# A change to a kernel

A Trainium2 kernel in raw Bass. Each change is traced through the code before it is run; then its result is given, and at the end why.

## The inputs

From the reference program:

~~~python
kernel_name = 'mk_pixart_seq_d2_seqx_r8_73e909'
~~~

The reference program's inputs, by name, type and shape:

~~~text
x: float32 [2, 512, 128]
ctx_1024: float32 [2, 77, 128]
cond_1024: float32 [2, 128]
L0_xcond_ln1_g: float32 [128]
L0_xcond_ln1_b: float32 [128]
L0_xcond_aff1_w: float32 [128, 256]
L0_xcond_aff1_b: float32 [256]
L0_xcond_ln2_g: float32 [128]
L0_xcond_ln2_b: float32 [128]
L0_xcond_aff2_w: float32 [128, 256]
L0_xcond_aff2_b: float32 [256]
L0_xcond_sa_qw: float32 [128, 128]
L0_xcond_sa_qb: float32 [128]
L0_xcond_sa_kw: float32 [128, 128]
L0_xcond_sa_kb: float32 [128]
L0_xcond_sa_vw: float32 [128, 128]
L0_xcond_sa_vb: float32 [128]
L0_xcond_sa_ow: float32 [128, 128]
L0_xcond_sa_ob: float32 [128]
L0_xcond_ca_qw: float32 [128, 128]
L0_xcond_ca_qb: float32 [128]
L0_xcond_ca_kw: float32 [128, 128]
L0_xcond_ca_kb: float32 [128]
L0_xcond_ca_vw: float32 [128, 128]
L0_xcond_ca_vb: float32 [128]
L0_xcond_ca_ow: float32 [128, 128]
L0_xcond_ca_ob: float32 [128]
L0_xcond_ffn_w1: float32 [128, 512]
L0_xcond_ffn_b1: float32 [512]
L0_xcond_ffn_w2: float32 [512, 128]
L0_xcond_ffn_b2: float32 [128]
L1_xcond_ln_gamma: float32 [128]
L1_xcond_ln_beta: float32 [128]
L1_xcond_Wq: float32 [128, 128]
L1_xcond_Wk: float32 [128, 128]
L1_xcond_Wv: float32 [128, 128]
L1_xcond_router_W: float32 [384, 3]
L1_xcond_router_b: float32 [3]
L1_xcond_e_w1: float32 [3, 384, 256]
L1_xcond_e_b1: float32 [3, 256]
L1_xcond_e_w2: float32 [3, 256, 128]
L1_xcond_e_b2: float32 [3, 128]
L1_xcond_gate_w1: float32 [384, 128]
L1_xcond_gate_b1: float32 [128]
L1_xcond_gate_w2: float32 [128, 128]
L1_xcond_gate_b2: float32 [128]
L1_xcond_out_w: float32 [128, 128]
L1_xcond_out_b: float32 [128]
~~~

## The kernel

This version passes the check below. Parts that the changes do not touch are left out, as marked.

~~~python
from contextlib import ExitStack
import concourse.bass as bass
from concourse import mybir
F32 = mybir.dt.float32
BF16 = mybir.dt.bfloat16
ALU = mybir.AluOpType
ACT = mybir.ActivationFunctionType
AX = mybir.AxisListType
B, L, D = 2, 512, 128
H, DH = 16, 8
LC = 77
DFF = 512
P = 128
# ... lines 14 to 19 stand in the diff
HEADS = 4
GROUPS = H // HEADS
PARTS = 3
Q_RUNS = [(0, 3), (1, 2), (2, 1)]
K_RUNS = [(None, 3), (None, 2), (None, 1)]
# ... lines 25 to 28 left out
VECTORS = [("ln1_g", 1), ("ln1_b", 1), ("aff1_b", 2), ("ln2_g", 1), ("ln2_b", 1), ("aff2_b", 2),
# ... lines 30 to 39 left out
def places(fields):
    at, out = 0, {}
# ... lines 42 to 45 left out
VEC_AT, _ = places(VECTORS)
EARLY_AT, EARLY_N = places(EARLY)
LATE_AT, LATE_N = places(LATE)
SELF, CROSS = 0, 1
TWO_ONES = 1 + 0x3F80 / 2 ** 23
EVENTS = (4 * QT, 4)
# ... lines 52 to 54 left out
def plan():
    steps = []
    units = [(kind, b, g) for kind in (SELF, CROSS) for b in range(B) for g in range(GROUPS)]
    rounds = [(u, kt) for u in units for kt in range(QT if u[0] == SELF else 1)]
    todo = [(u, e) for u in units for e in range(EVENTS[u[0]])]
    due = {}
    reach = 2 * GROUPS
    def maxima(last_unit):
        if todo and units.index(todo[0][0]) < last_unit:
            u, e = todo.pop(0)
            steps.append(("maxima", u, e))
            if e == EVENTS[u[0]] - 1:
# ... lines 67 to 72 stand in the diff
    for _ in range(WARM):
        maxima(2)
        steps.append(("warm",))
    for n, (unit, kt) in enumerate(rounds):
# ... lines 77 to 88 stand in the diff
            put(n + 2, 0, ("natural", kind, b, r))
            put(n + 2, 1, ("normalise", kind, b, r))
            if r == 1:
                put(n + 2, 5, ("turn", kind, b))
                put(n + 3, 2, ("project", kind, b))
                put(n + 3, 3, ("residual", kind, b))
                if kind == SELF:
                    put(n + 3, 6, ("queries", b))
                    put(n + 4, 1, ("rests", b))
                    put(n + 5, 6, ("reach", (3 + b) * GROUPS))
        for place, token in enumerate(ROUND):
            for step in due.pop((n, place), []):
                if step[0] == "reach":
                    reach = step[1]
                else:
# ... lines 104 to 119 stand in the diff
    for s in steps:
        k = s[0]
        out.append(seen.get(k, 0))
        seen[k] = out[-1] + 1
    return out
def block_program(nc, x_nat, x_T, early, late, router_b, e_b2, out_T):
    steps = plan()
    nth = counts(steps)
    TURNS = {"mrows": "mT_out", "natural": "o_out", "turn": "oT_out", "project": "x_out",
             "queries": "rest_qx"}
    bank_reader, before = [], None
    for st, n in zip(steps, nth):
        bank_reader.append(before)
        if st[0] in TURNS:
            before = (TURNS[st[0]], n + 1)
    event_at, ev = {}, 0
    for s in steps:
# ... lines 137 to 142 stand in the diff
    with ExitStack() as ctx:
        def sb(name, shape, dt=F32):
            return ctx.enter_context(nc.sbuf_tensor(name, shape, dt))
        def psum(name, shape, dt=F32):
            return ctx.enter_context(nc.psum_tensor(name, shape, dt))
# ... lines 148 to 150 left out
        xT = sb("xT", [P, B, L])
        w_early = sb("w_early", [P, EARLY_N])
        w_late = sb("w_late", [P, LATE_N])
        rb_row = sb("rb_row", [1, E])
        b2_rows = sb("b2_rows", [E, D])
        ident = sb("ident", [P, P])
        ident16 = sb("ident16", [P, P], BF16)
        ones_row = sb("ones_row", [1, P])
        pick = sb("pick", [E, E, P])
        half = sb("half", [P, B * QT])
        stats = sb("stats", [P, B * QT, 6])
        mv = sb("mv", [P, B * QT, 2])
        rstd = sb("rstd", [P, B * QT])
        aff = sb("aff", [P, 2, 2, B])
        lnA = sb("lnA", [P, 2, B])
        lnB = sb("lnB", [P, 2, B])
        normed = sb("normed", [P, B * QT, D])
        xnT = sb("xnT", [P, B, L])
# ... lines 169 to 176 left out
        VS = sb("VS", [P, B * QT, H, 32])
        VX = sb("VX", [LC, B, H, 32])
        PT = sb("PT", [P, 2, HEADS, L])
# ... lines 180 to 189 left out
        kfold = sb("kfold", [P, B * LC])
        v1 = sb("v1", [LC, B, D])
        hbias = sb("hbias", [P, E * RC + 1, B])
        rbias = sb("rbias", [P, B, E])
        hT = VS[:, :, :, :].rearrange("p (b a) h c -> p b (a h c)", b=B).rearrange("p b (f t) -> p b f t", t=L)
        s1 = sb("s1", [P, B, QT, LC])
        mx1 = sb("mx1", [P, B, QT])
        sum1 = sb("sum1", [P, B, QT])
        rec1 = sb("rec1", [P, B, QT])
        p1T = sb("p1T", [LC, B, L])
        evT = sb("evT", [P, B, L])
        lg = sb("lg", [P, B, QT, E])
        rmx = sb("rmx", [P, B, QT])
        rsum = sb("rsum", [P, B, QT])
        rrec = sb("rrec", [P, B, QT])
        prT = sb("prT", [E, B, L])
        eh = sb("eh", [P, B, E * RC + 1, L])
        rtT = PT[:, 0, 0:2, :]
        gT = PT[:, 0, 2:4, :]
        dT = PT[:, 1, 0:2, :]
        S = psum("S", [P, 2, 512])
        ST = psum("ST", [P, 4, 512])
        UP = psum("UP", [P, 512])
        MB = psum("MB", [P, 512])
        MB16 = MB[:, :].bitcast(BF16)
        def bank(b, i):
            n = 4 * b + i
# ... lines 217 to 222 stand in the diff
        def ve(name, i=0, n=1):
            at = EARLY_AT["vec"] + VEC_AT[name] + i
            return w_early[:, at:at + n]
        def we(name, i=0, n=D):
            at = EARLY_AT[name] + i * D
            return w_early[:, at:at + n]
        def wl(name, i=0, n=D):
            at = LATE_AT[name] + i * D
            return w_late[:, at:at + n]
# ... lines 232 to 248 left out
        def _(sp):
            sp.dma_start(xn[:, :, :], x_nat).then_inc(s["ld_x"], 16)
            sp.dma_start(w_early[:, :], early).then_inc(s["ld_early"], 16)
            sp.dma_start(w_late[:, :], late).then_inc(s["ld_late"], 16)
            sp.dma_start(xT[:, :, :], x_T).then_inc(s["ld_xT"], 16)
            sp.dma_start(rb_row[:, :], router_b).then_inc(s["ld_small"], 16)
            sp.dma_start(b2_rows[:, :], e_b2).then_inc(s["ld_small"], 16)
            def stack(scr, dense, runs, done):
                at = 0
                for first, times in runs:
# ... lines 259 to 262 left out
                    sp.dma_start(scr[at:at + times].rearrange("i p t -> p i t"), src).then_inc(done, 16)
# ... lines 264 to 302 left out
            for b in range(B):
                sp.wait_ge(s["y_out"], b + 1)
                sp.dma_start(out_T[b], dT[:, b, :]).then_inc(s["stored"], 16)
            sp.wait_ge(s["stored"], 16 * B)
        @block.gpsimd
        def _(pool):
            g = nc.gpsimd
            g.memset(ident[:, :], 0.0).then_inc(s["zeros_set"], 1)
            g.memset(ident16[:, :], 0.0).then_inc(s["zeros_set"], 1)
            g.memset(pick[:, :, :], 0.0).then_inc(s["zeros_set"], 1)
# ... lines 313 to 323 left out
            g.tensor_tensor(rstd[:, :], rstd[:, :], half[:, :], ALU.pow).then_inc(s["rstd_out"], 1)
# ... lines 325 to 331 left out
            for i, step in enumerate(steps):
                if step[0] == "split":
                    n = nth[i]
                    sl = n % RING
                    k, b, grp = step[1:]
                    pool.wait_ge(s["max_out"], event_at[(k, b, grp), EVENTS[k] - 1] + 1)
                    if n >= RING:
                        pool.wait_ge(s["mrows_ready"], n - RING + 1)
                    g.tensor_copy(mpart[:, sl, :, :, 0, :], negm[:, sl, :, :, :]).then_inc(s["mp1"], 1)
                    pool.wait_ge(s["mp1"], 2 * n + 1)
                    g.tensor_tensor(mrest[:, sl, :, :, :], negm[:, sl, :, :, :], mpart[:, sl, :, :, 0, :], ALU.subtract).then_inc(s["mp1"], 1)
                    pool.wait_ge(s["mp1"], 2 * n + 2)
# ... lines 344 to 353 stand in the diff
        def _(pe):
            mm = nc.tensor.matmul
            pe.wait_ge(s["consts"], 4)
            pe.wait_ge(s["ld_early"], 16)
            cond = ve("cond", 0, B)
            for i in range(2):
                last = mm(MB[:, B * i:B * i + B], we("aff1_w", i), cond, start=True, stop=True)
# ... lines 361 to 366 left out
            for b in range(B):
                pe.wait_ge(s[f"xnT_out{b}"], 1)
                mm(ST[:, 2 * b, :] if b else S[:, 0, :], we("sa_qw"), xnT[:, b, :], start=True, stop=True).then_inc(s["q_ready"], 1)
                mm(ST[:, 3, :] if b else S[:, 1, :], we("sa_kw"), xnT[:, b, :], start=True, stop=True).then_inc(s["k_ready"], 1)
# ... lines 371 to 379 left out
            mm(MB[:, B * LC:2 * B * LC], wl("Wk"), ctxT, start=True, stop=True).then_inc(s["ctx_ready"], 1)
# ... lines 381 to 387 left out
            at = B * LC
# ... lines 389 to 404 left out
            def maxima(unit, e):
                kind, b, g = unit
                n = event_at[unit, e]
                if n == 0:
                    pe.wait_ge(s["rest_q"], 1)
                    pe.wait_ge(s["rest_k"], 1)
                    pe.wait_ge(s["ones_set"], 8)
                if kind == SELF:
                    pe.wait_ge(s[f"strips_{b}"], 2 * STRIP_DMAS)
                else:
                    pe.wait_ge(s[f"strips_qx{b}"], STRIP_DMAS)
                    pe.wait_ge(s["strips_kx"], STRIP_DMAS)
                if n >= 2:
                    pe.wait_ge(s["max_out"], n - 1)
                p = e % 2
                r = slice(STRIP * p, STRIP * p + STACK)
                if kind == SELF:
                    i, jj = e // 4, e // 2 % 2
                    last = mm(S[:, n % 2, :], QS[r, b, 2 * g + jj, i * P:(i + 1) * P],
                              KS[r, b, 2 * g + jj, :], start=True, stop=True)
                else:
                    for t in range(2):
                        for jj in range(2):
                            q0 = (2 * (e // 2) + t) * P
                            last = mm(S[:, n % 2, (2 * t + jj) * LC:(2 * t + jj + 1) * LC],
                                      QX[r, b, 2 * g + jj, q0:q0 + P], KX[r, 2 * g + jj, b * LC:(b + 1) * LC],
                                      start=True, stop=True)
                last.then_inc(s["s_ready"], 1)
            def scores(unit, kt, n, jj):
                kind, b, g = unit
                if n == 0:
                    pe.wait_ge(s["rest_q"], B)
                    pe.wait_ge(s["rest_k"], B)
                    pe.wait_ge(s["small_out"], 1)
                    pe.wait_ge(s["v1_out"], 1)
                m = mrows_nth[unit]
# ... lines 441 to 446 stand in the diff
                        last = mm(ST[:, 2 * jj + p, :], KS[r, b, 2 * g + jj, kt * P:(kt + 1) * P],
                                  QS[r, b, 2 * g + jj, :], start=True, stop=True)
                    else:
                        last = mm(ST[0:LC, 2 * jj + p, :], KX[r, 2 * g + jj, b * LC:(b + 1) * LC],
                                  QX[r, b, 2 * g + jj, :], start=True, stop=True)
                last.then_inc(s["st_ready"], 1)
            def values(unit, kt, n):
                kind, b, g = unit
                nk = QT if kind == SELF else 1
                first = g % 2 == 0 and kt == 0
# ... lines 457 to 465 left out
                pe.wait_ge(s["exp_out"], 2 * n + 2)
# ... lines 467 to 475 left out
            for i, step in enumerate(steps):
# ... lines 477 to 507 left out
                elif kind == "turn":
                    pe.wait_ge(s["o_out"], 2 * nth[i] + 2)
                    for t in range(QT):
                        last = nc.tensor.transpose(MB[:, t * P:(t + 1) * P], O[:, t, :], ident[:, :])
                    last.then_inc(s["turn_ready"], 1)
                elif kind == "project":
                    pe.wait_ge(s["oT_out"], nth[i] + 1)
                    mm(MB[:, :], wl("sa_ow" if step[1] == SELF else "ca_ow"), OT[:, :], start=True, stop=True).then_inc(s["proj_ready"], 1)
                elif kind == "queries":
# ... lines 517 to 600 stand in the diff
            def first_part(ps, bias, dense, out_sem):
                a(dense, ps, ACT.Identity, bias=bias).then_inc(out_sem, 1)
            act.wait_ge(s["ld_early"], 16)
            act.wait_ge(s["aff_out"], 1)
            act.wait_ge(s["normT_ready"], 2)
            a(xnT[:, 1, :], ST[:, 1, :], ACT.Identity, bias=lnB[:, 0, 1:2], scale=lnA[:, 0, 1:2]).then_inc(s["xnT_out1"], 1)
            def values_out(b):
# ... lines 608 to 611 left out
                for sl in range(2):
                    nc.scalar.copy(dst[:, :, sl, :, 16 * sl:16 * sl + DH], src[:, :, sl, :, :]).then_inc(s["v_out"], 1)
# ... lines 614 to 620 left out
            nc.scalar.copy(kT1[:, :], MB[:, B * LC:2 * B * LC]).then_inc(s["kT1_out"], 1)
# ... lines 622 to 625 left out
            for sl in range(2):
                nc.scalar.copy(dst[:, :, sl, :, 16 * sl:16 * sl + DH], src[:, :, sl, :, :]).then_inc(s["vx_out"], 1)
            nc.scalar.copy(v1[:, :, :], ST[0:LC, 0, B * D:2 * B * D].rearrange("p (b d) -> p b d", b=B)).then_inc(s["v1_out"], 1)
# ... lines 629 to 632 left out
            for i, step in enumerate(steps):
                kind = step[0]
                if kind == "exps":
                    unit, kt, n, jj = step[1:]
# ... lines 637 to 640 left out
                    a(PT[0:rows, n % 2, 2 * jj:2 * jj + 2, :], ST[0:rows, 2 * jj:2 * jj + 2, :], ACT.Exp,
                      scale=SCALE).then_inc(s["exp_out"], 1)
                elif kind == "mrows":
# ... lines 644 to 647 left out
                    nc.scalar.copy(mT[:, n % 2, :], MB16[0:PARTS * HEADS, 0:L]).then_inc(s["mT_out"], 1)
                elif kind == "gather":
# ... lines 650 to 654 left out
                    nc.scalar.copy(U[:, n % 2, :], UP[:, :]).then_inc(s["u_out"], 1)
                elif kind == "turn":
                    act.wait_ge(s["turn_ready"], nth[i] + 1)
                    if nth[i]:
                        act.wait_ge(s["proj_ready"], nth[i])
                    nc.scalar.copy(OT[:, :], MB[:, :]).then_inc(s["oT_out"], 1)
                elif kind == "queries":
                    b = step[1]
# ... lines 663 to 697 stand in the diff
            dve.wait_ge(s["ld_x"], 16)
            for t in range(B * QT):
                v.bn_stats(stats[:, t, :], xn[:, t, :]).then_inc(s["bn_out"], 1)
            for t in range(B * QT):
                dve.wait_ge(s["bn_out"], t + 1)
                last = v.bn_aggr(mv[:, t, :], stats[:, t, :])
            last.then_inc(s["stats_out"], 1)
            dve.wait_ge(s["stats_out"], 1)
            v.tensor_scalar(rstd[:, :], mv[:, :, 1], EPS, None, ALU.add).then_inc(s["rstd_in"], 1)
# ... lines 707 to 709 left out
            for t in range(B * QT):
                v.tensor_scalar(normed[:, t, :], xn[:, t, :], mv[:, t, 0:1], rstd[:, t:t + 1],
                                ALU.subtract, ALU.mult).then_inc(s["normed_out"], 1)
            dve.wait_ge(s["normT_ready"], 1)
            dve.wait_ge(s["aff_out"], 1)
            v.tensor_scalar(xnT[:, 0, :], ST[:, 0, :], lnA[:, 0, 0:1], lnB[:, 0, 0:1], ALU.mult, ALU.add).then_inc(s["xnT_out0"], 1)
            def later_parts(ps, bias, dense, rem, n, outs):
                first, r, second, third = [s[x] for x in outs]
                dve.wait_ge(first, n)
                v.scalar_tensor_tensor(rem, ps, bias, dense[:, 0, :], ALU.add, ALU.subtract).then_inc(r, 1)
# ... lines 720 to 722 left out
                v.tensor_tensor(dense[:, 2, :], rem, dense[:, 1, :], ALU.subtract).then_inc(third, 1)
            Q_OUTS = ("q1_out", "rest_q", "q2_out", "q3_out")
            K_OUTS = ("k1_out", "rest_k", "k2_out", "k3_out")
            later_parts(S[:, 0, :], ve("sa_qb"), part[:, 0, :, :], rest[:, 0, :], 1, Q_OUTS)
            later_parts(S[:, 1, :], ve("sa_kb"), part[:, 1, :, :], rest[:, 1, :], 1, K_OUTS)
            later_parts(MB[:, 0:B * LC], ve("ca_kb"), partx[:, :, :], restx[:, :], 1,
                        ("kx1_out", "kx_rest", "kx2_out", "kx3_out"))
            dve.wait_ge(s["small_ready"], 1)
            v.tensor_copy(kfold[:, :], ST[:, 1, 0:B * LC]).then_inc(s["kfold_out"], 1)
            at = B * LC
            modulation(dve, v, s, aff, lnA, lnB, ST[:, 1, at:at + 2 * B], ve, 1, "aff2_b", "ln2_g", "ln2_b", s["aff_out"])
            at += 2 * B
# ... lines 735 to 741 stand in the diff
                v.tensor_tensor(hbias[:, NE - 1:NE, b], hp[:, NE - 1:NE, b], ve("gate_b1"), ALU.add)
            at += B * NE
            v.tensor_copy(rbias[:, :, :], ST[:, 1, at:at + B * E].rearrange("p (b e) -> p b e", b=B)).then_inc(s["small_out"], 1)
            later_parts(ST[:, 2, :], ve("sa_qb"), part[:, 0, :, :], rest[:, 0, :], 2, Q_OUTS)
            later_parts(ST[:, 3, :], ve("sa_kb"), part[:, 1, :, :], rest[:, 1, :], 2, K_OUTS)
            for i, step in enumerate(steps):
                kind = step[0]
                if kind == "maxima":
                    (k, b, g), e = step[1:]
# ... lines 751 to 753 left out
                    if k == SELF:
                        v.tensor_reduce(negm[:, slot, e // 4, e % 2, e // 2 % 2:e // 2 % 2 + 1], S[:, n % 2, :], AX.X,
                                        ALU.max, negate=True).then_inc(s["max_out"], 1)
                    else:
                        c = 2 * (e // 2)
                        v.tensor_reduce(negm[:, slot, c:c + 2, e % 2, :],
                                        S[:, n % 2, 0:4 * LC].rearrange("p (t jj k) -> p t jj k", t=2, jj=2), AX.X,
                                        ALU.max, negate=True).then_inc(s["max_out"], 1)
                elif kind == "normalise":
# ... lines 763 to 766 left out
                    v.reciprocal(rden[:, n % 2, :, :], MB[:, :].rearrange("p (t js c) -> p t js c", t=QT, c=16)[:, :, :, DH]).then_inc(s["rden_out"], 1)
# ... lines 768 to 776 left out
                elif kind == "residual":
                    k, b = step[1:]
                    n = nth[i]
                    dve.wait_ge(s["proj_ready"], n + 1)
                    if n == 0:
                        dve.wait_ge(s["ld_xT"], 16)
                    v.scalar_tensor_tensor(xT[:, b, :], MB[:, :], csa[:, k:k + 1], xT[:, b, :], ALU.add, ALU.add).then_inc(s["x_out"], 1)
                elif kind == "rests":
# ... lines 785 to 869 stand in the diff
    return wl("e_w1", (part * E + c // RC) * RC + c % RC)
def router_w(w_late, part):
    at = LATE_AT["router_W"] + part * E
    return w_late[:, at:at + E]
def last_round(steps, gather):
    _, kind, b, r = gather
    return max(s[3] for s in steps if s[0] == "values" and s[1] == (kind, b, 2 * r + 1))
def modulation(dve, v, s, aff, lnA, lnB, ps, ve, site, bias, g, bb, out_sem):
    for i in range(2):
        last = v.tensor_scalar(aff[:, site, i, :], ps[:, B * i:B * i + B], ve(bias, i), None, ALU.add)
    last.then_inc(s["mod_step"], 1)
    dve.wait_ge(s["mod_step"], 2 * site + 1)
    v.tensor_scalar(lnA[:, site, :], aff[:, site, 0, :], ve(g), None, ALU.mult)
    v.tensor_scalar(lnB[:, site, :], aff[:, site, 0, :], ve(bb), None, ALU.mult).then_inc(s["mod_step"], 1)
    dve.wait_ge(s["mod_step"], 2 * site + 2)
    v.tensor_tensor(lnB[:, site, :], lnB[:, site, :], aff[:, site, 1, :], ALU.add).then_inc(out_sem, 1)
def kernel(**inputs):
# ... lines 887 to 901 left out
    late = dict(a, ctxT=a["ctx_1024"].reshape(B * LC, D).T, WqT=a["Wq"].T, ffn_w2=wide(a["ffn_w2"]),
                router_W=wide(a["router_W"]), gate_w1=wide(a["gate_w1"]),
                e_w1=a["e_w1"].reshape(E, 3, P, RH).transpose(2, 1, 0, 3).reshape(P, -1),
                e_w2=wide(a["e_w2"].reshape(E * RH, D)))
# ... lines 906 to 920 left out
~~~

## The check

Each version is built for the chip and then run in the instruction-level simulator with its race detector on. The run must end, and the outputs must be finite and agree with the reference within bounds. A version can fail by a data race, a semaphore race, a deadlock, NaN or inf, wrong values, a read of memory that it has not written, or a refusal by the build. The simulator fills memory that was never written with NaN and refuses most reads of bytes that still belong to an earlier tile. The race detector takes semaphore waits and drains, with what follows from them, as order. Queue order serves between TensorE's matmuls and transposes, except in the row-tile case below; on another engine it does not order a compute instruction's write after an earlier compute instruction's read, whatever the distance. It also counts as data races, when nothing orders them, two engines on one PSUM bank and 32-partition quadrant, reads included; two matmuls from different row tiles of one tiling mode into one bank and quadrant; and two Pool instructions in which different Q7 cores both read or both write the same 16 partitions, the cores being counted from each operand's start partition. A wait on an engine's compute instruction covers its earlier compute instructions. Most reads of SBUF or PSUM bytes last written under another tensor's name are refused, padding included.

## Change 1, to the kernel above

~~~diff
--- before.py
+++ after.py
@@ -14,6 +14,8 @@
 QT = L // P
 E, RH = 3, 256
 RC = RH // P
+NE = E * RC + 1
+NF = DFF // P
 EPS = 1e-5
 SCALE = 1.0 / (DH ** 0.5)
 SCALE1 = D ** -0.5
@@ -67,6 +69,10 @@
                 steps.append(("split",) + u)
     def put(n, place, step):
         due.setdefault((n, place), []).append(step)
+    def flush():
+        for where in sorted(due):
+            steps.extend(due[where])
+        due.clear()
     for _ in range(EVENTS[SELF]):
         maxima(1)
     steps.append(("mrows",) + units[0])
@@ -77,12 +83,25 @@
         kind, b, g = unit
         at = units.index(unit)
         last = kt == (QT if kind == SELF else 1) - 1
+        if unit == (CROSS, 1, 0):
+            steps.append(("values",) + rounds[n - 1] + (n - 1,))
+            flush()
+            steps.append(("norm", 0, 0))
+            steps.append(("norm_back", 0, 0))
+            steps.append(("ffn1", 0))
+            for k in range(GROUPS):
+                for _ in range(EVENTS[CROSS]):
+                    maxima(len(units))
+            for k in range(GROUPS // 2):
+                steps.append(("mrows", CROSS, 1, k))
+            steps.append(("ffn2", 0))
+            for k in range(GROUPS // 2, GROUPS):
+                steps.append(("mrows", CROSS, 1, k))
+            steps.append(("norm", 1, 0))
         if kind == SELF and kt == 2 and units[at + 1][0] == SELF:
             put(n, 4, ("mrows",) + units[at + 1])
-        if kind == CROSS:
-            while todo and units.index(todo[0][0]) <= at:
-                maxima(at + 1)
-            steps.append(("mrows",) + unit)
+        if unit == (SELF, 1, GROUPS - 1):
+            put(n - 1, 4, ("mrows", CROSS, 0, kt))
         if last and g % 2 == 1:
             r = g // 2
             put(n + 1, 4, ("gather", kind, b, r))
@@ -104,16 +123,27 @@
                     steps.append(step)
             if token == "M":
                 maxima(reach)
-            elif token == "V" and n:
+            elif token == "V" and n and unit != (CROSS, 1, 0):
                 steps.append(("values",) + rounds[n - 1] + (n - 1,))
             elif token == "V":
-                steps.extend([("warm",)] * 2)
+                if n == 0:
+                    steps.extend([("warm",)] * 2)
             else:
                 steps.append(("scores", unit, kt, n, token))
                 steps.append(("exps", unit, kt, n, token))
+    steps.append(("norm_back", 1, 0))
     steps.append(("values",) + rounds[-1] + (len(rounds) - 1,))
-    for where in sorted(due):
-        steps.extend(due[where])
+    steps.append(("context", 0))
+    flush()
+    steps += [("context_probs", 0), ("norm", 0, 1), ("context_value", 0), ("router", 0)]
+    steps += [("hidden", 0, c) for c in range(2)]
+    steps += [("norm_back", 0, 1), ("router_probs", 0)]
+    steps += [("hidden", 0, c) for c in range(2, NE)]
+    steps += [("ffn1", 1), ("combine", 0), ("ffn2", 1), ("norm", 1, 1), ("out", 0), ("norm_back", 1, 1)]
+    steps += [("context", 1), ("context_probs", 1), ("context_value", 1), ("router", 1)]
+    steps += [("hidden", 1, c) for c in range(2)] + [("router_probs", 1)]
+    steps += [("hidden", 1, c) for c in range(2, NE)]
+    steps += [("combine", 1), ("out", 1)]
     return steps
 def counts(steps):
     seen, out = {}, []
@@ -137,6 +167,14 @@
         if s[0] == "maxima":
             event_at[s[1:]] = ev
             ev += 1
+    norm_nth = {s[1:]: nth[i] for i, s in enumerate(steps) if s[0] == "norm"}
+    residual_nth = {s[1:]: nth[i] for i, s in enumerate(steps) if s[0] == "residual"}
+    nback_nth = {}
+    for s in steps:
+        if s[0] == "norm_back":
+            nback_nth[s[1:]] = s[1] + 1
+    ROUNDS = sum(s[0] == "scores" for s in steps) // 2
+    CROSS_1 = ROUNDS - GROUPS
     split_nth = {s[1:]: nth[i] for i, s in enumerate(steps) if s[0] == "split"}
     mrows_nth = {s[1:]: nth[i] for i, s in enumerate(steps) if s[0] == "mrows"}
     queries_nth = {s[1]: nth[i] for i, s in enumerate(steps) if s[0] == "queries"}
@@ -217,6 +255,8 @@
             if n < 4:
                 return ST[:, n, :]
             return [S[:, 0, :], S[:, 1, :], UP[:, :], MB[:, :]][n - 4]
+        def norm_bank(site, b, i):
+            return S[:, i, :] if (site, b) == (1, 0) else bank(b, i)
         scr_q = nc.dram_tensor("scr_q", [2 * B, 6, P, L], BF16, kind="Internal").ap()
         scr_k = nc.dram_tensor("scr_k", [B, 6, P, L], BF16, kind="Internal").ap()
         scr_kx = nc.dram_tensor("scr_kx", [6, P, B * LC], BF16, kind="Internal").ap()
@@ -344,10 +384,9 @@
                     g.tensor_copy(mpart[:, sl, :, :, 1, :], mrest[:, sl, :, :, :]).then_inc(s["mp2"], 1)
                     pool.wait_ge(s["mp2"], n + 1)
                     g.tensor_tensor(mpart[:, sl, :, :, 2, :], mrest[:, sl, :, :, :], mpart[:, sl, :, :, 1, :], ALU.subtract).then_inc(s["mparts"], 1)
-            for site in range(2):
-                for b in range(B):
-                    n = site * B + b
-                    pool.wait_ge(s["n_var"], n + 1)
+                elif step[0] == "norm":
+                    b = step[2]
+                    pool.wait_ge(s["n_var"], nth[i] + 1)
                     g.tensor_tensor(rstd[:, b * QT:(b + 1) * QT], rstd[:, b * QT:(b + 1) * QT],
                                     half[:, b * QT:(b + 1) * QT], ALU.pow).then_inc(s["n_rstd"], 1)
         @block.tensor
@@ -441,6 +480,8 @@
                 pe.wait_ge(s[f"mrows_in{m % 2}"], 32 * (m // 2 + 1))
                 if n:
                     pe.wait_ge(s["exp_out"], 2 * (n - 1) + jj + 1)
+                if n == CROSS_1:
+                    pe.wait_ge(s["x3_out"], 1)
                 for p in range(2):
                     r = slice(STRIP * p, STRIP * p + STACK + PARTS)
                     if kind == SELF:
@@ -517,84 +558,95 @@
                     b = step[1]
                     pe.wait_ge(s["x_out"], b + 1)
                     mm(MB[:, :], wl("ca_qw"), xT[:, b, :], start=True, stop=True).then_inc(s["qx_ready"], 1)
-            def norm(site, b):
-                n = site * B + b
-                if site == 0:
-                    pe.wait_ge(s["x_out"], B + B)
-                else:
-                    pe.wait_ge(s["x3_out"], b + 1)
-                for t in range(QT):
-                    last = nc.tensor.transpose(bank(b, 0)[:, t * P:(t + 1) * P], xT[:, b, t * P:(t + 1) * P], ident[:, :])
-                last.then_inc(s["n_ready"], 1)
-            def norm_back(site, b):
-                n = site * B + b
-                pe.wait_ge(s["n_normed"], n + 1)
-                for t in range(QT):
-                    last = nc.tensor.transpose(bank(b, 1)[:, t * P:(t + 1) * P], normed[:, b * QT + t, :], ident[:, :])
-                last.then_inc(s["nT_ready"], 1)
-            for b in range(B):
-                norm(0, b)
-            for b in range(B):
-                norm_back(0, b)
-            for b in range(B):
-                pe.wait_ge(s[f"nT_out{b}"], 1)
-                for c in range(DFF // P):
-                    mm(bank(b, c), wl("ffn_w1", c), xnT[:, b, :], start=True, stop=True).then_inc(s["f_ready"], 1)
-            for b in range(B):
-                pe.wait_ge(s["f_out"], (DFF // P) * (b + 1))
-                for c in range(DFF // P):
-                    last = mm(bank(b, 3), wl("ffn_w2", c), hT[:, b, c, :], start=(c == 0), stop=(c == DFF // P - 1))
-                last.then_inc(s["f2_ready"], 1)
-            for b in range(B):
-                norm(1, b)
-            for b in range(B):
-                norm_back(1, b)
-            for b in range(B):
-                pe.wait_ge(s[f"nT_out{b}"], 2)
-                for t in range(QT):
-                    last = mm(bank(b, 2)[:, t * LC:(t + 1) * LC], xnT[:, b, t * P:(t + 1) * P],
-                              kfold[:, b * LC:(b + 1) * LC], start=True, stop=True)
-                last.then_inc(s["l_s_ready"], 1)
-            for b in range(B):
-                pe.wait_ge(s["l_p"], b + 1)
-                for t in range(QT):
-                    last = nc.tensor.transpose(bank(b, 3)[0:LC, t * P:(t + 1) * P], s1[:, b, t, :], ident[:, :])
-                last.then_inc(s["l_pT"], 1)
-            for b in range(B):
-                pe.wait_ge(s["l_pT_out"], b + 1)
-                mm(bank(b, 0), v1[:, b, :], p1T[:, b, :], start=True, stop=True).then_inc(s["l_ev"], 1)
-            for b in range(B):
-                pe.wait_ge(s["l_ev_out"], b + 1)
-                for t in range(QT):
-                    o = bank(b, 2)[:, t * E:(t + 1) * E]
-                    mm(o, xnT[:, b, t * P:(t + 1) * P], router_w(w_late, 0), start=True, stop=False)
-                    last = mm(o, evT[:, b, t * P:(t + 1) * P], router_w(w_late, 1), start=False, stop=True)
-                last.then_inc(s["r_ready"], 1)
-            for b in range(B):
-                for c in range(E * RC + 1):
-                    n = b * (E * RC + 1) + c
+                elif kind == "norm":
+                    site, b = step[1:]
+                    if site == 0:
+                        pe.wait_ge(s["x_out"], residual_nth[CROSS, b] + 1)
+                        if b == 0:
+                            pe.wait_ge(s["exp_out"], 2 * CROSS_1)
+                        else:
+                            pe.wait_ge(s["nT_out0"], 2)
+                    else:
+                        pe.wait_ge(s["x3_out"], b + 1)
+                        if b == 0:
+                            pe.wait_ge(s["max_out"], len(event_at))
+                    for t in range(QT):
+                        last = nc.tensor.transpose(norm_bank(site, b, 0)[:, t * P:(t + 1) * P], xT[:, b, t * P:(t + 1) * P], ident[:, :])
+                    last.then_inc(s["n_ready"], 1)
+                elif kind == "norm_back":
+                    site, b = step[1:]
+                    pe.wait_ge(s["n_normed"], norm_nth[site, b] + 1)
+                    for t in range(QT):
+                        last = nc.tensor.transpose(norm_bank(site, b, 1)[:, t * P:(t + 1) * P], normed[:, b * QT + t, :], ident[:, :])
+                    last.then_inc(s["nT_ready"], 1)
+                elif kind == "ffn1":
+                    b = step[1]
+                    pe.wait_ge(s[f"nT_out{b}"], 1)
+                    for c in range(NF):
+                        mm(bank(b, c), wl("ffn_w1", c), xnT[:, b, :], start=True, stop=True).then_inc(s["f_ready"], 1)
+                elif kind == "ffn2":
+                    b = step[1]
+                    for c in range(NF):
+                        pe.wait_ge(s["f_out"], NF * (b + 1) if c == 0 else NF * b + c + 1)
+                        last = mm(bank(b, 3), wl("ffn_w2", c), hT[:, b, c, :], start=(c == 0), stop=(c == NF - 1))
+                    last.then_inc(s["f2_ready"], 1)
+                elif kind == "context":
+                    b = step[1]
+                    pe.wait_ge(s[f"nT_out{b}"], 2)
+                    if b == 0:
+                        pe.wait_ge(s["exp_out"], 2 * ROUNDS)
+                    for t in range(QT):
+                        last = mm(bank(b, 2)[:, t * LC:(t + 1) * LC], xnT[:, b, t * P:(t + 1) * P],
+                                  kfold[:, b * LC:(b + 1) * LC], start=True, stop=True)
+                    last.then_inc(s["l_s_ready"], 1)
+                elif kind == "context_probs":
+                    b = step[1]
+                    pe.wait_ge(s["l_p"], b + 1)
+                    for t in range(QT):
+                        last = nc.tensor.transpose(bank(b, 3)[0:LC, t * P:(t + 1) * P], s1[:, b, t, :], ident[:, :])
+                    last.then_inc(s["l_pT"], 1)
+                elif kind == "context_value":
+                    b = step[1]
+                    pe.wait_ge(s["l_pT_out"], b + 1)
+                    mm(bank(b, 0), v1[:, b, :], p1T[:, b, :], start=True, stop=True).then_inc(s["l_ev"], 1)
+                elif kind == "router":
+                    b = step[1]
+                    pe.wait_ge(s["l_ev_out"], b + 1)
+                    for t in range(QT):
+                        o = bank(b, 2)[:, t * E:(t + 1) * E]
+                        mm(o, xnT[:, b, t * P:(t + 1) * P], router_w(w_late, 0), start=True, stop=False)
+                        last = mm(o, evT[:, b, t * P:(t + 1) * P], router_w(w_late, 1), start=False, stop=True)
+                    last.then_inc(s["r_ready"], 1)
+                elif kind == "hidden":
+                    b, c = step[1:]
+                    n = nth[i]
                     if c >= 3:
                         pe.wait_ge(s["e_out"], n - 2)
                     o = bank(b, (0, 1, 3)[c % 3])
                     mm(o, e_w1(wl, c, 0), xnT[:, b, :], start=True, stop=False)
                     mm(o, e_w1(wl, c, 1), evT[:, b, :], start=False, stop=True).then_inc(s["e_ready"], 1)
-                pe.wait_ge(s["r_p"], b + 1)
-                for t in range(QT):
-                    last = nc.tensor.transpose(bank(b, 2)[0:E, t * P:(t + 1) * P], lg[:, b, t, :], ident[:, :])
-                last.then_inc(s["r_pT"], 1)
-            for b in range(B):
-                pe.wait_ge(s["e_out"], (b + 1) * (E * RC + 1))
-                pe.wait_ge(s["r_pT_out"], b + 1)
-                for e in range(E):
-                    mm(bank(b, e), pick[:, e, :], prT[:, b, :], start=True, stop=True).then_inc(s["pb_ready"], 1)
-                mm(bank(b, 3), b2_rows[:, :], prT[:, b, :], start=True, stop=False)
-                for c in range(E * RC):
-                    pe.wait_ge(s["e_scaled"], b * E * RC + c + 1)
-                    last = mm(bank(b, 3), wl("e_w2", c), eh[:, b, c, :], start=False, stop=(c == E * RC - 1))
-                last.then_inc(s["e2_ready"], 1)
-                mm(bank(b, 0), wl("gate_w2"), eh[:, b, E * RC, :], start=True, stop=True).then_inc(s["g2_ready"], 1)
-                pe.wait_ge(s["rt_out"], b + 1)
-                mm(bank(b, 1), wl("out_w"), rtT[:, b, :], start=True, stop=True).then_inc(s["d_ready"], 1)
+                elif kind == "router_probs":
+                    b = step[1]
+                    pe.wait_ge(s["r_p"], b + 1)
+                    for t in range(QT):
+                        last = nc.tensor.transpose(bank(b, 2)[0:E, t * P:(t + 1) * P], lg[:, b, t, :], ident[:, :])
+                    last.then_inc(s["r_pT"], 1)
+                elif kind == "combine":
+                    b = step[1]
+                    pe.wait_ge(s["e_out"], (b + 1) * NE)
+                    pe.wait_ge(s["r_pT_out"], b + 1)
+                    for e in range(E):
+                        mm(bank(b, e), pick[:, e, :], prT[:, b, :], start=True, stop=True).then_inc(s["pb_ready"], 1)
+                    mm(bank(b, 3), b2_rows[:, :], prT[:, b, :], start=True, stop=False)
+                    for c in range(E * RC):
+                        pe.wait_ge(s["e_scaled"], b * E * RC + c + 1)
+                        last = mm(bank(b, 3), wl("e_w2", c), eh[:, b, c, :], start=False, stop=(c == E * RC - 1))
+                    last.then_inc(s["e2_ready"], 1)
+                elif kind == "out":
+                    b = step[1]
+                    mm(bank(b, 0), wl("gate_w2"), eh[:, b, E * RC, :], start=True, stop=True).then_inc(s["g2_ready"], 1)
+                    pe.wait_ge(s["rt_out"], b + 1)
+                    mm(bank(b, 1), wl("out_w"), rtT[:, b, :], start=True, stop=True).then_inc(s["d_ready"], 1)
         @block.scalar
         def _(act):
             a = nc.scalar.activation
@@ -663,35 +715,43 @@
                     act.wait_ge(s["qx_ready"], b + 1)
                     act.wait_ge(s["stack_qx0"] if b else s["stack_q1"], STACK_DMAS)
                     first_part(MB[:, :], ve("ca_qb"), part[:, 0, 0, :], s["qx1_out"])
-            NF = DFF // P
-            act.wait_ge(s["nT_ready"], 2)
-            a(xnT[:, 1, :], bank(1, 1), ACT.Identity, bias=lnB[:, 1, 1:2], scale=lnA[:, 1, 1:2]).then_inc(s["nT_out1"], 1)
-            for b in range(B):
-                for c in range(NF):
-                    act.wait_ge(s["f_ready"], b * NF + c + 1)
-                    a(hT[:, b, c, :], bank(b, c), ACT.Gelu, bias=ve("ffn_b1", c)).then_inc(s["f_out"], 1)
-            act.wait_ge(s["nT_ready"], B + 2)
-            a(xnT[:, 1, :], bank(1, 1), ACT.Identity, bias=ve("ln_beta"), scale=ve("ln_gamma")).then_inc(s["nT_out1"], 1)
-            for b in range(B):
-                act.wait_ge(s["l_sub"], b + 1)
-                a(s1[:, b, :, :], s1[:, b, :, :], ACT.Exp, scale=SCALE1).then_inc(s["l_exp"], 1)
-            for b in range(B):
-                act.wait_ge(s["l_pT"], b + 1)
-                nc.scalar.copy(p1T[:, b, :], bank(b, 3)[0:LC, :]).then_inc(s["l_pT_out"], 1)
-            for b in range(B):
-                act.wait_ge(s["l_ev"], b + 1)
-                nc.scalar.copy(evT[:, b, :], bank(b, 0)).then_inc(s["l_ev_out"], 1)
-            for b in range(B):
-                act.wait_ge(s["r_sub"], b + 1)
-                a(lg[:, b, :, :], lg[:, b, :, :], ACT.Exp).then_inc(s["r_exp"], 1)
-            NE = E * RC + 1
-            for b in range(B):
-                for c in range(NE):
-                    act.wait_ge(s["e_ready"], b * NE + c + 1)
+                elif kind == "norm_back":
+                    site, b = step[1:]
+                    act.wait_ge(s["nT_ready"], norm_nth[site, b] + 1)
+                    if site == 0:
+                        scale, bias = lnA[:, 1, b:b + 1], lnB[:, 1, b:b + 1]
+                    else:
+                        scale, bias = ve("ln_gamma"), ve("ln_beta")
+                    a(xnT[:, b, :], norm_bank(site, b, 1), ACT.Identity, bias=bias, scale=scale).then_inc(s[f"nT_out{b}"], 1)
+                elif kind == "ffn1":
+                    b = step[1]
+                    for c in range(NF):
+                        act.wait_ge(s["f_ready"], b * NF + c + 1)
+                        a(hT[:, b, c, :], bank(b, c), ACT.Gelu, bias=ve("ffn_b1", c)).then_inc(s["f_out"], 1)
+                elif kind == "context":
+                    b = step[1]
+                    act.wait_ge(s["l_sub"], b + 1)
+                    a(s1[:, b, :, :], s1[:, b, :, :], ACT.Exp, scale=SCALE1).then_inc(s["l_exp"], 1)
+                elif kind == "context_probs":
+                    b = step[1]
+                    act.wait_ge(s["l_pT"], b + 1)
+                    nc.scalar.copy(p1T[:, b, :], bank(b, 3)[0:LC, :]).then_inc(s["l_pT_out"], 1)
+                elif kind == "context_value":
+                    b = step[1]
+                    act.wait_ge(s["l_ev"], b + 1)
+                    nc.scalar.copy(evT[:, b, :], bank(b, 0)).then_inc(s["l_ev_out"], 1)
+                elif kind == "router":
+                    b = step[1]
+                    act.wait_ge(s["r_sub"], b + 1)
+                    a(lg[:, b, :, :], lg[:, b, :, :], ACT.Exp).then_inc(s["r_exp"], 1)
+                elif kind == "hidden":
+                    b, c = step[1:]
+                    act.wait_ge(s["e_ready"], nth[i] + 1)
                     a(eh[:, b, c, :], bank(b, (0, 1, 3)[c % 3]), ACT.Silu, bias=hbias[:, c, b:b + 1]).then_inc(s["e_out"], 1)
-            for b in range(B):
-                act.wait_ge(s["g2_ready"], b + 1)
-                a(gT[:, b, :], bank(b, 0), ACT.Sigmoid, bias=ve("gate_b2")).then_inc(s["g_out"], 1)
+                elif kind == "out":
+                    b = step[1]
+                    act.wait_ge(s["g2_ready"], b + 1)
+                    a(gT[:, b, :], bank(b, 0), ACT.Sigmoid, bias=ve("gate_b2")).then_inc(s["g_out"], 1)
         @block.vector
         def _(dve):
             v = nc.vector
@@ -735,7 +795,6 @@
             v.tensor_tensor(csa[:, 0:1], ST[:, 1, at:at + 1], ve("sa_ob"), ALU.add)
             v.tensor_tensor(csa[:, 1:2], ST[:, 1, at + 1:at + 2], ve("ca_ob"), ALU.add)
             at += 2
-            NE = E * RC + 1
             for b in range(B):
                 hp = ST[:, 1, at:at + B * NE].rearrange("p (c b) -> p c b", b=B)
                 v.tensor_tensor(hbias[:, 0:NE - 1, b], hp[:, 0:NE - 1, b], ve("e_b1", 0, NE - 1), ALU.add)
@@ -785,85 +844,81 @@
                     b = step[1]
                     later_parts(MB[:, :], ve("ca_qb"), part[:, 0, :, :], rest[:, 0, :], b + 1,
                                 ("qx1_out", "rest_qx", "qx2_out", "qx3_out"))
-            def norm_stats(site, b):
-                n = site * B + b
-                dve.wait_ge(s["n_ready"], n + 1)
-                for t in range(QT):
-                    last = v.bn_stats(stats[:, b * QT + t, :], bank(b, 0)[:, t * P:(t + 1) * P])
-                last.then_inc(s["n_stats"], 1)
-                dve.wait_ge(s["n_stats"], n + 1)
-                for t in range(QT):
-                    last = v.bn_aggr(mv[:, b * QT + t, :], stats[:, b * QT + t, :])
-                last.then_inc(s["n_aggr"], 1)
-                dve.wait_ge(s["n_aggr"], n + 1)
-                v.tensor_scalar(rstd[:, b * QT:(b + 1) * QT], mv[:, b * QT:(b + 1) * QT, 1], EPS, None, ALU.add).then_inc(s["n_var"], 1)
-            def norm_apply(site, b):
-                n = site * B + b
-                dve.wait_ge(s["n_rstd"], n + 1)
-                for t in range(QT):
-                    k = b * QT + t
-                    last = v.tensor_scalar(normed[:, k, :], bank(b, 0)[:, t * P:(t + 1) * P], mv[:, k, 0:1],
-                                           rstd[:, k:k + 1], ALU.subtract, ALU.mult)
-                last.then_inc(s["n_normed"], 1)
-            for b in range(B):
-                norm_stats(0, b)
-            for b in range(B):
-                norm_apply(0, b)
-            dve.wait_ge(s["nT_ready"], 1)
-            v.tensor_scalar(xnT[:, 0, :], bank(0, 1), lnA[:, 1, 0:1], lnB[:, 1, 0:1], ALU.mult, ALU.add).then_inc(s["nT_out0"], 1)
-            for b in range(B):
-                dve.wait_ge(s["f2_ready"], b + 1)
-                v.scalar_tensor_tensor(xT[:, b, :], bank(b, 3), ve("ffn_b2"), xT[:, b, :], ALU.add, ALU.add).then_inc(s["x3_out"], 1)
-            for b in range(B):
-                norm_stats(1, b)
-            for b in range(B):
-                norm_apply(1, b)
-            dve.wait_ge(s["nT_ready"], B + 1)
-            v.tensor_scalar(xnT[:, 0, :], bank(0, 1), ve("ln_gamma"), ve("ln_beta"), ALU.mult, ALU.add).then_inc(s["nT_out0"], 1)
-            for b in range(B):
-                sc = bank(b, 2)[:, 0:QT * LC].rearrange("p (t k) -> p t k", t=QT)
-                dve.wait_ge(s["l_s_ready"], b + 1)
-                v.tensor_reduce(mx1[:, b, :], sc, AX.X, ALU.max).then_inc(s["l_max"], 1)
-                dve.wait_ge(s["l_max"], b + 1)
-                v.tensor_tensor(s1[:, b, :, :], sc, mx1[:, b, :].unsqueeze(2).to_broadcast([P, QT, LC]), ALU.subtract).then_inc(s["l_sub"], 1)
-            for b in range(B):
-                dve.wait_ge(s["l_exp"], b + 1)
-                v.tensor_reduce(sum1[:, b, :], s1[:, b, :, :], AX.X, ALU.add).then_inc(s["l_sum"], 1)
-                dve.wait_ge(s["l_sum"], b + 1)
-                v.reciprocal(rec1[:, b, :], sum1[:, b, :]).then_inc(s["l_rec"], 1)
-                dve.wait_ge(s["l_rec"], b + 1)
-                v.tensor_tensor(s1[:, b, :, :], s1[:, b, :, :], rec1[:, b, :].unsqueeze(2).to_broadcast([P, QT, LC]), ALU.mult).then_inc(s["l_p"], 1)
-            for b in range(B):
-                dve.wait_ge(s["r_ready"], b + 1)
-                v.tensor_tensor(lg[:, b, :, :], bank(b, 2)[:, 0:QT * E].rearrange("p (t e) -> p t e", t=QT),
-                                rbias[:, b, :].unsqueeze(1).to_broadcast([P, QT, E]), ALU.add).then_inc(s["r_lg"], 1)
-                dve.wait_ge(s["r_lg"], b + 1)
-                v.tensor_reduce(rmx[:, b, :], lg[:, b, :, :], AX.X, ALU.max).then_inc(s["r_mx"], 1)
-                dve.wait_ge(s["r_mx"], b + 1)
-                v.tensor_tensor(lg[:, b, :, :], lg[:, b, :, :], rmx[:, b, :].unsqueeze(2).to_broadcast([P, QT, E]), ALU.subtract).then_inc(s["r_sub"], 1)
-            for b in range(B):
-                dve.wait_ge(s["r_exp"], b + 1)
-                v.tensor_reduce(rsum[:, b, :], lg[:, b, :, :], AX.X, ALU.add).then_inc(s["r_sum"], 1)
-                dve.wait_ge(s["r_sum"], b + 1)
-                v.reciprocal(rrec[:, b, :], rsum[:, b, :]).then_inc(s["r_rec"], 1)
-                dve.wait_ge(s["r_rec"], b + 1)
-                v.tensor_tensor(lg[:, b, :, :], lg[:, b, :, :], rrec[:, b, :].unsqueeze(2).to_broadcast([P, QT, E]), ALU.mult).then_inc(s["r_p"], 1)
-            for b in range(B):
-                dve.wait_ge(s["r_pT"], b + 1)
-                v.tensor_copy(prT[:, b, :], bank(b, 2)[0:E, :]).then_inc(s["r_pT_out"], 1)
-            for b in range(B):
-                for e in range(E):
-                    dve.wait_ge(s["pb_ready"], b * E + e + 1)
-                    for c in range(RC):
-                        k = e * RC + c
-                        v.tensor_tensor(eh[:, b, k, :], eh[:, b, k, :], bank(b, e), ALU.mult).then_inc(s["e_scaled"], 1)
-                dve.wait_ge(s["e2_ready"], b + 1)
-                v.tensor_copy(rtT[:, b, :], bank(b, 3)).then_inc(s["rt_out"], 1)
-                dve.wait_ge(s["d_ready"], b + 1)
-                dve.wait_ge(s["g_out"], b + 1)
-                v.scalar_tensor_tensor(dT[:, b, :], bank(b, 1), ve("out_b"), gT[:, b, :], ALU.add, ALU.mult).then_inc(s["d_out"], 1)
-                dve.wait_ge(s["d_out"], b + 1)
-                v.tensor_tensor(dT[:, b, :], dT[:, b, :], xT[:, b, :], ALU.add).then_inc(s["y_out"], 1)
+                elif kind == "norm":
+                    site, b = step[1:]
+                    n = nth[i]
+                    dve.wait_ge(s["n_ready"], n + 1)
+                    for t in range(QT):
+                        last = v.bn_stats(stats[:, b * QT + t, :], norm_bank(site, b, 0)[:, t * P:(t + 1) * P])
+                    last.then_inc(s["n_stats"], 1)
+                    dve.wait_ge(s["n_stats"], n + 1)
+                    for t in range(QT):
+                        last = v.bn_aggr(mv[:, b * QT + t, :], stats[:, b * QT + t, :])
+                    last.then_inc(s["n_aggr"], 1)
+                    dve.wait_ge(s["n_aggr"], n + 1)
+                    v.tensor_scalar(rstd[:, b * QT:(b + 1) * QT], mv[:, b * QT:(b + 1) * QT, 1], EPS, None, ALU.add).then_inc(s["n_var"], 1)
+                elif kind == "norm_back":
+                    site, b = step[1:]
+                    dve.wait_ge(s["n_rstd"], norm_nth[site, b] + 1)
+                    for t in range(QT):
+                        k = b * QT + t
+                        last = v.tensor_scalar(normed[:, k, :], norm_bank(site, b, 0)[:, t * P:(t + 1) * P], mv[:, k, 0:1],
+                                               rstd[:, k:k + 1], ALU.subtract, ALU.mult)
+                    last.then_inc(s["n_normed"], 1)
+                elif kind == "ffn2":
+                    b = step[1]
+                    dve.wait_ge(s["f2_ready"], b + 1)
+                    v.scalar_tensor_tensor(xT[:, b, :], bank(b, 3), ve("ffn_b2"), xT[:, b, :], ALU.add, ALU.add).then_inc(s["x3_out"], 1)
+                elif kind == "context":
+                    b = step[1]
+                    sc = bank(b, 2)[:, 0:QT * LC].rearrange("p (t k) -> p t k", t=QT)
+                    dve.wait_ge(s["l_s_ready"], b + 1)
+                    v.tensor_reduce(mx1[:, b, :], sc, AX.X, ALU.max).then_inc(s["l_max"], 1)
+                    dve.wait_ge(s["l_max"], b + 1)
+                    v.tensor_tensor(s1[:, b, :, :], sc, mx1[:, b, :].unsqueeze(2).to_broadcast([P, QT, LC]), ALU.subtract).then_inc(s["l_sub"], 1)
+                elif kind == "context_probs":
+                    b = step[1]
+                    dve.wait_ge(s["l_exp"], b + 1)
+                    v.tensor_reduce(sum1[:, b, :], s1[:, b, :, :], AX.X, ALU.add).then_inc(s["l_sum"], 1)
+                    dve.wait_ge(s["l_sum"], b + 1)
+                    v.reciprocal(rec1[:, b, :], sum1[:, b, :]).then_inc(s["l_rec"], 1)
+                    dve.wait_ge(s["l_rec"], b + 1)
+                    v.tensor_tensor(s1[:, b, :, :], s1[:, b, :, :], rec1[:, b, :].unsqueeze(2).to_broadcast([P, QT, LC]), ALU.mult).then_inc(s["l_p"], 1)
+                elif kind == "router":
+                    b = step[1]
+                    dve.wait_ge(s["r_ready"], b + 1)
+                    v.tensor_tensor(lg[:, b, :, :], bank(b, 2)[:, 0:QT * E].rearrange("p (t e) -> p t e", t=QT),
+                                    rbias[:, b, :].unsqueeze(1).to_broadcast([P, QT, E]), ALU.add).then_inc(s["r_lg"], 1)
+                    dve.wait_ge(s["r_lg"], b + 1)
+                    v.tensor_reduce(rmx[:, b, :], lg[:, b, :, :], AX.X, ALU.max).then_inc(s["r_mx"], 1)
+                    dve.wait_ge(s["r_mx"], b + 1)
+                    v.tensor_tensor(lg[:, b, :, :], lg[:, b, :, :], rmx[:, b, :].unsqueeze(2).to_broadcast([P, QT, E]), ALU.subtract).then_inc(s["r_sub"], 1)
+                elif kind == "router_probs":
+                    b = step[1]
+                    dve.wait_ge(s["r_exp"], b + 1)
+                    v.tensor_reduce(rsum[:, b, :], lg[:, b, :, :], AX.X, ALU.add).then_inc(s["r_sum"], 1)
+                    dve.wait_ge(s["r_sum"], b + 1)
+                    v.reciprocal(rrec[:, b, :], rsum[:, b, :]).then_inc(s["r_rec"], 1)
+                    dve.wait_ge(s["r_rec"], b + 1)
+                    v.tensor_tensor(lg[:, b, :, :], lg[:, b, :, :], rrec[:, b, :].unsqueeze(2).to_broadcast([P, QT, E]), ALU.mult).then_inc(s["r_p"], 1)
+                    dve.wait_ge(s["r_pT"], b + 1)
+                    v.tensor_copy(prT[:, b, :], bank(b, 2)[0:E, :]).then_inc(s["r_pT_out"], 1)
+                elif kind == "combine":
+                    b = step[1]
+                    for e in range(E):
+                        dve.wait_ge(s["pb_ready"], b * E + e + 1)
+                        for c in range(RC):
+                            k = e * RC + c
+                            v.tensor_tensor(eh[:, b, k, :], eh[:, b, k, :], bank(b, e), ALU.mult).then_inc(s["e_scaled"], 1)
+                    dve.wait_ge(s["e2_ready"], b + 1)
+                    v.tensor_copy(rtT[:, b, :], bank(b, 3)).then_inc(s["rt_out"], 1)
+                elif kind == "out":
+                    b = step[1]
+                    dve.wait_ge(s["d_ready"], b + 1)
+                    dve.wait_ge(s["g_out"], b + 1)
+                    v.scalar_tensor_tensor(dT[:, b, :], bank(b, 1), ve("out_b"), gT[:, b, :], ALU.add, ALU.mult).then_inc(s["d_out"], 1)
+                    dve.wait_ge(s["d_out"], b + 1)
+                    v.tensor_tensor(dT[:, b, :], dT[:, b, :], xT[:, b, :], ALU.add).then_inc(s["y_out"], 1)
 def e_w1(wl, c, part):
     if c == E * RC:
         return wl("gate_w1", part)
~~~

### Trace

1. The diff, in its order.
 - Constants: `NE` = 7 and `NF` = 4 move to module level.
 - `flush()`: appends all of `due` to `steps` and clears it.
 - Plan, at unit `(CROSS, 1, 0)`: values, flush, norm 0 0, ffn1 0, the CROSS 1 maxima, its four mrows, ffn2 0 and norm 1 0 are inserted.
 - Plan, mrows: the per-unit CROSS mrows just before each round is removed, with its catch-up loop over maxima. `put(n - 1, 4, ("mrows", CROSS, 0, kt))` takes its place for batch 0.
 - Plan tail: the late layers become steps.
 - Tables: `norm_nth`, `residual_nth`, `ROUNDS`, `CROSS_1`; `norm_bank` puts site 1, batch 0 in S banks 0 and 1.
 - Pool, PE, ACT, DVE: the loops after the step loop become branches inside it, with semaphores n_*, nT_*, f_*, l_*, r_*, e_*, d_*.

2. Constants and names. `NF` = 512/128 = 4 and `NE` = 3*2+1 = 7. `hbias` and `eh` have `E * RC + 1` = 7 entries, so the sizes agree. The local `NE` and `NF` lines are removed, and every reader finds the module name. This closes.

3. Round numbers. `units` holds 8 SELF units at 4 rounds each, then 8 CROSS units at one round each. Rounds 0 to 31 are SELF, with `(SELF, 1, 3)` at 28 to 31. Rounds 32 to 35 are `(CROSS, 0, 0..3)`, and 36 to 39 are `(CROSS, 1, 0..3)`. So `ROUNDS` = 40 and `CROSS_1` = 36, consistent with the waits that use them.

4. `flush()` at round 36. `due` may hold a `("reach", 16)` entry, put at (31 + 5, 6) = (36, 6). Does it become a step? Yes, since `steps.extend(due[where])` does not filter. In the printed dispatch each branch compares a named kind, so a "reach" step matches none of the printed ones; `counts` accepts any name. `reach` then stays at 12, but the CROSS 1 maxima are issued with `maxima(len(units))`, which does not need it. No fault follows.

5. The CROSS 0 mrows. Question: at which place does the plan emit them? The new lines are `if unit == (SELF, 1, GROUPS - 1):` and `put(n - 1, 4, ("mrows", CROSS, 0, kt))`. They run while round n is being planned, n = 28, 29, 30, 31 with kt = 0, 1, 2, 3. The keys are (27, 4), (28, 4), (29, 4) and (30, 4). `put` only does `due.setdefault((n, place), []).append(step)`.
 The consumer is `for step in due.pop((n, place), []):` inside `for place, token in enumerate(ROUND):`, with the current n.
 - n = 28: key (27, 4) is created; places (28, 0), (28, 1), ... are popped. The pops for 27 ended one iteration earlier.
 - n = 29: key (28, 4) is created; the pops are for 29.
 - n = 31: key (30, 4) is created; the pops are for 31.
 None of the four keys is popped by the round loop.

6. Is there another way out of `due` before round 32? `flush()` is called under `if unit == (CROSS, 1, 0):`, at n = 36, and once at the end. The old line that emitted mrows directly, `steps.append(("mrows",) + unit)` under `if kind == CROSS:`, is removed. The SELF rule `put(n, 4, ("mrows",) + units[at + 1])` requires `units[at + 1][0] == SELF`, so it stops with `(SELF, 1, 3)`. So the four CROSS 0 mrows enter `steps` at round 36, after the scores steps of rounds 32 to 35.

7. Does the consumer need them earlier? In `scores`: `m = mrows_nth[unit]`, then `pe.wait_ge(s[f"mrows_in{m % 2}"], 32 * (m // 2 + 1))`, with no condition around it. The SELF mrows are ordinals 0 to 7: the first before the rounds, the other seven by the SELF rule. At the flush the sorted keys give `(CROSS, 0, 0)` ordinal 8, then 9, 10, 11. At round 32, m = 8, and the wait is `mrows_in0` >= 32 * 5 = 160. Ordinals 0, 2, 4 and 6 on that semaphore account for 32 * 4 = 128, as the SELF waits' own numbers show: ordinal 6 waits for 128.

8. Can the missing 32 arrive while PE stands there? They belong to mrows ordinal 8. The mrows step is PE work into MB, followed by ACT's `nc.scalar.copy(mT[:, n % 2, :], MB16[0:PARTS * HEADS, 0:L])` under `elif kind == "mrows":`, then DMAs whose lines are left out. PE runs `for i, step in enumerate(steps)` in plan order, so its part of ordinal 8 stands behind the scores of round 32. The Trainium skill states that each engine has its own instruction stream and synchronises with others only through semaphores, so nothing moves PE past an unmet wait. PE waits for 160 on a count whose last 32 depend on a later PE instruction. The wait is never met.

9. Could another engine stop sooner for the same cause? Pool's split waits `mrows_ready` >= n - RING + 1; `RING` is not printed. With a small ring, the splits of late CROSS 0 units wait on mrows 8 or later as well. That only adds members to the same cycle.

10. CROSS 1 mrows, briefly. They are appended directly before round 36's scores, so that group has no such inversion. The up to sixteen maxima run ahead of them; their two S slots are guarded by PE's printed wait `max_out` >= n - 1. PE does not reach them in any case.

11. `norm_bank` in S, briefly. Norm 1 0 waits `max_out` >= `len(event_at)`, so every DVE read of S by maxima is over first. ffn1 0 writes ST banks after norm 0 0 waited `exp_out` >= 72, and the scores at round 36 wait `x3_out` >= 1, which follows the reads of hT's products. These guards look sound.

12. Is there an earlier fault before round 32? Plan steps up to round 31 keep their order, and the removed CROSS branch had no effect in SELF rounds. The new late branches all lie after the stuck wait. No data race on the printed lines precedes it.

13. Weighing. The mrows of CROSS batch 0 are filed under rounds whose places are already past, so they come out four rounds after the scores that need them. This is certain on every schedule and comes before any new bank sharing. The forecast is that PE stands for ever at the scores of round 32 and the run does not end.

Verdict before the run: it deadlocks (chance of passing: 3 in 100).

### Result

The version deadlocked.

~~~text
DeadlockException: Deadlock detected!
simulate(): machine quiescent with 15 timeline(s) still parked — deadlock:
  Core 0: SP waits for DVE, DVE waits for PE, PE waits for SP.
  Core 0: SP is stuck at I-126 (DMACopy, kernel.py:303): qx3_out (Sem180) is 1 and must be >= 2. DVE I-2762 (TensorTensor, kernel.py:783) would add 1, but comes 6 instructions after I-2751, where DVE is stuck.
  Core 0: DVE is stuck at I-2751 (Re
~~~

## Trying a fix

Steps 5 to 8 found it: `put(n - 1, 4, ...)` files under a past round. SP, stuck at I-126 with `qx3_out` 1 of 2, likely stands before ordinal 8's mrows copies; DVE waits at I-2751, whose text is cut. Filing under `n` supplies ordinals 8 to 11 before round 32.

~~~diff
--- before.py
+++ after.py
@@ -102,5 +102,5 @@
             put(n, 4, ("mrows",) + units[at + 1])
         if unit == (SELF, 1, GROUPS - 1):
-            put(n - 1, 4, ("mrows", CROSS, 0, kt))
+            put(n, 4, ("mrows", CROSS, 0, kt))
         if last and g % 2 == 1:
             r = g // 2
~~~

Keys (28, 4) to (31, 4) are popped in their own rounds, after ordinal 7 at (26, 4) and before the scores of round 32. The working SELF order needs at least four maxima a round, so each CROSS 0 split should precede its mrows. The risk is reuse of the two `mT` slots before the scores wait, whose ACT guard is left out, and late-layer steps not yet reached. CROSS 1 needs the same guard, so a pass is likely. Chance of passing: 85 in 100.

The patched version passed the check.

The run confirms that filing the four steps under the current round cures the deadlock; the patched version was not run on a chip. Nothing of the change is given up. The place of the mrows copies in SP's stream and the ACT guard of `mT` were guesses at left-out lines, and the pass does not show which lines guard the slots. By plan order `put(n + 1, 4, ...)` would also precede each unit's scores.

## Why change 1 failed

The code's plan order decides the case: a wait must not stand, in its engine's order, ahead of that engine's own work on which its last increments depend. The earlier kernel was protected by `steps.append(("mrows",) + unit)` before each CROSS round. The Trainium skill's page on hangs lists unsatisfiable semaphore waits as a cause, so a chip would hang too (not run).

The trace in hindsight. Step 5 decided it, and the counts of step 7 hold. Step 8's way back through ordinal 8's own PE work is sound, but the reported cycle closes by another way: SP stands at its wait for `qx3_out` >= 2, whose last increment comes from `("rests", 1)`, filed at (35, 1), after the scores of round 32. Both ways rest on the same late filing. Step 1's list leaves out `("norm_back", 0, 0)` and puts `ffn2 0` after all four CROSS 1 mrows, where the diff has it between the second and the third. Step 10 is false in "appended directly before round 36's scores": `("ffn2", 0)` and `("norm", 1, 0)` stand between. Step 13 is false in "four rounds after the scores that need them": the distances are 4, 3, 2 and 1. Step 9 rests on the unprinted `RING`, step 4 partly on left-out branches. The first result confirms the stuck PE and leaves Pool's part open. The guards of steps 10 and 11 were reached only in the patched version, and its pass bears them out under the check.

To carry over. When a planner files steps under a (round, place) key, check when the key is popped after it is created. The step must come out early enough that no engine meets a wait on its result before that engine's own part of the work on which the result depends.
